# A change to a kernel

A Trainium2 kernel in raw Bass. Each change is traced through the code before it is run; then its result is given, and at the end why.

## The inputs

The reference program's inputs, by name, type and shape:

~~~text
L0_attn_hidden_states: float32 [4, 1024, 128]
L0_attn_W_in: float32 [512, 128]
L0_attn_W_out: float32 [128, 256]
L0_attn_conv_w_fwd: float32 [256, 4]
L0_attn_conv_b_fwd: float32 [256]
L0_attn_Wx_fwd: float32 [96, 256]
L0_attn_Wdt_fwd: float32 [256, 64]
L0_attn_bdt_fwd: float32 [256]
L0_attn_A_log_fwd: float32 [256, 16]
L0_attn_D_fwd: float32 [256]
L0_attn_conv_w_rev: float32 [256, 4]
L0_attn_conv_b_rev: float32 [256]
L0_attn_Wx_rev: float32 [96, 256]
L0_attn_Wdt_rev: float32 [256, 64]
L0_attn_bdt_rev: float32 [256]
L0_attn_A_log_rev: float32 [256, 16]
L0_attn_D_rev: float32 [256]
L0_ffn_weight: float32 [128, 128]
L0_ffn_ln_gamma: float32 [128]
L0_ffn_ln_beta: float32 [128]
~~~

## The kernel

This version passes the check below. Parts that the changes do not touch are left out, as marked.

~~~python
import concourse.bass as bass
from concourse import mybir
from contextlib import ExitStack
BATCH, SEQ, MODEL = 4, 1024, 128
INNER, STATES, TAPS, RANK = 256, 16, 4, 64
P = 128
DT = INNER // P
CHUNK = 512
CHUNKS = SEQ // CHUNK
TT = CHUNK // P
TILES = BATCH * SEQ // P
FWD, REV = 0, 1
GROUPS = ((FWD, 0), (FWD, 1), (REV, 1), (REV, 0))
NG = len(GROUPS)
RING = 4
QUAD, BLOCK = 4, 32
NEAR = 2
FAR = QUAD // NEAR
# ... lines 19 to 25 stand in the diff
PROJECTIONS_READ = {"z0": 6, "z1": 6, "z2": 5, "z3": 7, "h0": 4, "h1": 6}
CLOSING = {"save": 3, "start sum": 3, "gate": 2, "output": 4, "residual": 5, "mean": 6, "deviation": 6,
           "scale": 8, "keep": 9, "transpose": 10, "affine": 13, "largest": 15}
EXPS_AFTER = ((2, 4, 6, 8, 10, 14, 14, 16, 18, 24, 24, 24, 26, 28, 30, 32),
              (2, 4, 6, 8, 10, 14, 14, 16, 18, 24, 24, 24, 26, 28, 30, 32),
              (2, 4, 6, 8, 10, 14, 15, 16, 18, 20, 22, 25, 26, 28, 30, 32),
              (2, 4, 6, 8, 10, 12, 14, 16, 18, 24, 24, 25, 26, 28, 30, 32))
B_AHEAD = 3
DA_BANKS = 3
STATE_QUADS = (((0, 1, 2, 3), (0, 3, 1, 2)),) * NG
TOKEN_QUADS = ((3,),) * NG
B_QUADS = STATES // QUAD - 1
DA_SLOTS = 4
DBX_RING = 4
TOKENS_TAKEN = (10, 0)
TOKENS_SCALED = (((3, 2), (12, 13, 14, 15)), ((2, 3), (0, 1, 2, 3, 4)))
# ... lines 42 to 47 left out
NPC = sum(len(units) for units in POOL_C)
# ... lines 49 to 51 left out
EXP, SILU, SOFTPLUS = "exp_and_others", "silu_and_others", "softplus"
# ... lines 53 to 58 left out
def by_token(s, n):
    return quad_of(s, n) in TOKEN_QUADS[s]
# ... lines 61 to 63 left out
def token_half(b, s, n, e):
    return len(TOKEN_HALVES) * b + TOKEN_HALVES.index((s, n, e))
# ... lines 66 to 71 left out
def products(b, s, k, f=2):
    with_quad = [i for i in range(NG) if k in TOKEN_QUADS[i]]
    return 2 * QUAD * (2 * (len(with_quad) * b + sum(i < s for i in with_quad)) + (f if s in with_quad else 0))
def last_with(b, s, k):
    for i in range(s, s - NG - 1, -1):
        if k in TOKEN_QUADS[i % NG]:
            return (b, i) if i >= 0 else (b - 1, i + NG)
def pool_b(b, s, n=0):
    return len(POOL_UNITS) * b + sum((i, m) < (s, n) for i, m in POOL_UNITS)
# ... lines 81 to 90 left out
def vector_c(b, s, n=0):
    return NVC * b + sum(UNITS - len(POOL_C[i]) for i in range(s)) + sum(m not in POOL_C[s] for m in range(n))
def for_vector(s, n):
    return n not in POOL_C[s] or n ^ 1 not in POOL_C[s]
def c_banks(b, s, n=0):
    whole = sum(for_vector(i, m) for i in range(NG) for m in range(0, UNITS, 2))
    return (whole * b + sum(for_vector(i, m) for i in range(s) for m in range(0, UNITS, 2))
            + sum(for_vector(s, m) for m in range(0, n, 2)))
def joined(s, n):
    return n not in POOL_C[s] and n ^ 1 not in POOL_C[s]
def pool_c(b, s, n=0):
    return NPC * b + sum(len(POOL_C[i]) for i in range(s)) + sum(m in POOL_C[s] for m in range(n))
def build(nc, h, w_in, w_out, conv_w_f, conv_b_f, wx_f, wdt_f, bdt_f, alog_f, d_f,
# ... lines 104 to 111 left out
    with ExitStack() as ctx:
        def sb(name, shape, dt=f32):
            return ctx.enter_context(nc.sbuf_tensor(name, shape, dt))
# ... lines 115 to 125 left out
        wdt_t = sb("wdt_t", [P, 2, DT, P])
# ... lines 127 to 129 left out
        bdt = sb("bdt", [P, 2, DT])
# ... lines 131 to 133 left out
        neg_a = sb("neg_a", [P, DT, QUAD, 2, STATES // QUAD])
        gamma_col = sb("gamma_col", [P, 1])
        beta_col = sb("beta_col", [P, 1])
        w_raw = sb("w_raw", [P, P])
        w_q = sb("w_q", [P, P])
        h_in = sb("h_in", [P, SEQ // P, P])
        h_res = sb("h_res", [P, SEQ // P, P])[:, :, :]
        PAD = TAPS - 1
        h_t = sb("h_t", [P, PAD + SEQ + PAD])
        silu_z = sb("silu_z", [P, DT, SEQ])
        xs = sb("xs", [P, 2, DT, CHUNK])
# ... lines 145 to 151 stand in the diff
        b_rep, c_rep = bc_rep[:, :, :, 0, :], bc_rep[:, :, :, 1, :]
        dbx = sb("dbx", [P, DBX_RING, DT, CHUNK])
        hs = sb("hs", [P, RING, DT, CHUNK])
        ch = sb("ch", [P, RING, DT, CHUNK])
        carry = sb("carry", [P, 2, UNITS])
        y_fwd = sb("y_fwd", [P, DT, CHUNK])
        b_cols = sb("b_cols", [P, 2, TT, QUAD])
        dbx_tok = {3: sb("dbx_tok", [P, TT, INNER // BLOCK, FAR, BLOCK, NEAR])}
        da_sb = sb("da_sb", [P, DA_SLOTS, CHUNK])
        w_scaled = [y_fwd[:, :, :].rearrange("p a (k m) -> p (a k) m", m=P).rearrange("p (k a) m -> p k a m", a=DT),
                    silu_z[:, 1, :].rearrange("p (k a m) -> p k a m", a=DT, m=P)]
# ... lines 163 to 168 left out
        bias = sb("bias", [P, 2, TT])
# ... lines 170 to 172 left out
        half = sb("half", [P, TILES])
# ... lines 174 to 187 left out
        rstd_last = ch[:, 1, 0, 0:TILES]
        bias_last = ch[:, 1, 1, 0:TILES]
        w_q_scaled = ch[:, 2, 0, 0:P]
        x1_rows = nc.dram_tensor("x1_rows", (P, TILES, P), f32).ap()
        xn_rows = nc.dram_tensor("xn_rows", (P, (BATCH - 1) * SEQ), f32).ap()
        bc_rows = nc.dram_tensor("bc_rows", (NG, STATES, 2, CHUNK), f32).ap()
        y_ps = pb("y_ps", [P, DT, CHUNK])
        da_ps = pb("da_ps", [P, DA_BANKS, CHUNK])
        c_ps = pb("c_ps", [P, 2, CHUNK])
        pre = pb("pre", [P, CHUNK])
# ... lines 198 to 204 stand in the diff
         w_sum, w_sum_all, wq_ready, wq_scaled, bias_last_ready, clipped, out_ps, mv_last_ready,
         rstd_last_ready, final_ready, stored, g_half, last_spread, last_rstd, x1_sum, final_dve,
         dtx_t_ps, dbx_ps, xn_stored, xn_in) = [sem(n) for n in (
# ... lines 208 to 214 stand in the diff
             "w_sum w_sum_all wq_ready wq_scaled bias_last_ready clipped out_ps mv_last_ready "
             "rstd_last_ready final_ready stored g_half last_spread last_rstd x1_sum final_dve "
             "dtx_t_ps dbx_ps xn_stored xn_in").split()]
        bc_in = [[sem(f"bc_in{half}_{k}") for k in range(B_QUADS)] for half in range(2)]
        tokens_scaled = {k: sem(f"tokens_scaled{k}") for k in (3,)}
        b_cols_in = [sem(f"b_cols_in{half}") for half in range(2)]
        step_in = [sem(f"step_in{r}") for r in range(2 * DT)]
        block = ctx.enter_context(nc.Block())
        def following(b, s):
            return (b, s + 1) if s + 1 < NG else (b + 1, 0)
        def before(b, s):
            return (b, s - 1) if s else (b - 1, NG - 1)
        def prepares(prepare, b, s, n, last):
            nxt = following(b, s)
            if not (last and s == NG - 1):
                for stage, step in LATER_STAGES.items():
                    if step == n:
                        prepare(*nxt, stage)
            if not (last and s >= NG - 2):
                for stage, step in FIRST_STAGES.items():
                    if step == n:
                        prepare(*following(*nxt), stage)
# ... lines 237 to 244 left out
        def chunk_of(s):
            c = GROUPS[s][1]
            return slice(c * CHUNK, (c + 1) * CHUNK)
        def in_scan_order(ap, s):
            return ap if GROUPS[s][0] == FWD else ap[:, ::-1]
        def last_bank(j):
            return (c_ps[:, 0, :], c_ps[:, 1, :], y_ps[:, 0, :], y_ps[:, 1, :],
                    da_ps[:, 0, :], da_ps[:, 1, :], da_ps[:, 2, :], pre[:])[j]
# ... lines 253 to 262 left out
        def last_column(s):
            return CHUNK - 1 if GROUPS[s][0] == FWD else 0
        @block.sync
        def _(sp):
# ... lines 267 to 279 left out
            sp.dma_start(h_in[:, 0:TT, :], h_tiles[0][:, 0:TT, :]).then_inc(h_first_in, 16)
            sp.dma_start(h_in[:, TT:2 * TT, :], h_tiles[0][:, TT:2 * TT, :]).then_inc(h_in_ready, 16)
            per_channel(conv_b[:, FWD], conv_b_f).then_inc(conv_b_in, 16)
# ... lines 283 to 285 left out
            load_step_weights(REV)
            sp.dma_start(w_in_raw[:, DT:2 * DT, :], w_in_quarters[:, DT:2 * DT, :]).then_inc(weights_in, 16)
            for g in (FWD, REV):
                _, _, _, _, bd, al, d = directions[g]
                per_channel(bdt[:, g], bd).then_inc(dt_cols_in, 16)
                sp.dma_start(a_log[:, g], al.rearrange("(a p) n -> p a n", p=P)).then_inc(dt_cols_in, 16)
                per_channel(d_col[:, g], d).then_inc(dt_cols_in, 16)
            sp.dma_start(conv_w[:, REV], conv_w_r.rearrange("(a p) k -> p a k", p=P)).then_inc(cols_in, 16)
            per_channel(conv_b[:, REV], conv_b_r).then_inc(cols_in, 16)
            sp.dma_start(gamma_col[:], ln_gamma.rearrange("(p o) -> p o", o=1)).then_inc(cols_in, 16)
            sp.dma_start(beta_col[:], ln_beta.rearrange("(p o) -> p o", o=1)).then_inc(cols_in, 16)
            def tokens_of(b):
                return h_tiles[b] if isinstance(b, int) else h_tiles[bass.ds(b, 1)].rearrange("o p t m -> p (o t) m")
            def store_rows(b, s):
                sp.wait_ge(x_dbl_sb, NG * b + s + 1)
                sp.dma_start(bc_rows[s].rearrange("n c t -> c n t"), x_dbl[0:2 * STATES, s % 2, :]).then_inc(rows_stored, 16)
            def load_step(b, s, r):
                group = NG * b + s
                if group == 0 and r < 2:
                    sp.wait_ge(first_dtx, 1)
                else:
                    sp.wait_ge(dtx_ready, group + 1)
                if group:
                    sp.wait_ge(da_ready, 2 * (UNITS * (group - 1) + last_of_slot(r) + 1))
                    sp.wait_ge(dbx_ready, pool_b(*before(b, s), last_of_slot(r) + 1))
# ... lines 311 to 317 left out
            def load_bc(b, s, k):
                group = NG * b + s
                sp.wait_ge(rows_stored, 16 * (group + 1))
                if group >= 2:
                    sp.wait_ge(dbx_ready, pool_b(*before(b, s)))
                    sp.wait_ge(ch_pool, pool_c(*before(b, s)))
# ... lines 324 to 328 left out
            def load_b_cols(b, s):
                group = NG * b + s
                sp.wait_ge(rows_stored, 16 * (group + 1))
                if group >= 2:
                    for k in TOKEN_QUADS[s]:
                        sp.wait_ge(tokens_scaled[k], products(*last_with(*before(*before(b, s)), k), k))
                first = min(TOKEN_QUADS[s])
                rows = bc_rows[s, QUAD * first:, 0, :]
                for t in range(TT):
                    sp.dma_start(b_cols[:, s % 2, t, QUAD * (first - 3):], rows[:, t * P:(t + 1) * P].rearrange("i p -> p i"),
# ... lines 339 to 351 left out
            def batch(b, first, last):
                for s in range(NG):
# ... lines 354 to 386 left out
                    if s == 0 and not first:
# ... lines 388 to 410 left out
        def _(pool):
# ... lines 412 to 418 left out
            nc.gpsimd.memset(half[:], -0.5).then_inc(half_ready, 1)
# ... lines 420 to 430 left out
                                        b_rep[:, s % 2, k, :].unsqueeze(1).to_broadcast([P, 2, CHUNK]),
                                        ALU.mult).then_inc(dbx_ready, 1)
            def times_c(b, s, n):
                group, k = NG * b + s, quad_of(s, n)
                pool.wait_ge(bc_in[s % 2][k], FAR * 16 * (group // 2 + 1))
                pool.wait_ge(scanned, 2 * (UNITS * group + n + 1))
                if not (group == 0 and n < RING):
                    pool.wait_ge(summed, UNITS * group + n - RING + 1)
                nc.gpsimd.tensor_tensor(ch[:, n % RING], hs[:, n % RING],
                                        c_rep[:, s % 2, k, :].unsqueeze(1).to_broadcast([P, 2, CHUNK]),
# ... lines 441 to 447 stand in the diff
                        pool.wait_ge(step_in[r], 2 * FAR * 16 * q)
                nc.gpsimd.tensor_tensor(dtx, dt, xs[:, s % 2], ALU.mult).then_inc(dtx_ready, 1)
            def both_norms(e):
                pool.wait_ge(mv_ready, e + 1)
                if e:
                    pool.wait_ge(x1_ready, TT * e)
                    pool.wait_ge(xn_ready, TT * e)
                nc.gpsimd.tensor_scalar(spread_of[:, 0, :], mv[:, :, 1], LN1_EPS, None, ALU.add).then_inc(spread_ready, 1)
                nc.gpsimd.tensor_scalar(spread_of[:, 1, :], mv[:, :, 1], 1.0 + LN2_EPS, LN1_EPS * LN2_EPS,
                                        ALU.mult, ALU.add).then_inc(spread_ready, 1)
                nc.gpsimd.tensor_scalar(neg_mean[:], mv[:, :, 0], -1.0, None, ALU.mult).then_inc(spread_ready, 1)
                pool.wait_ge(spread_ready, 3 * (e + 1))
                nc.gpsimd.tensor_tensor(rstd[:].rearrange("p l t -> p (l t)"), spread_of[:].rearrange("p l t -> p (l t)"),
                                        half[:, 0:2 * TT], ALU.pow).then_inc(rstd_ready, 1)
                pool.wait_ge(rstd_ready, e + 1)
                nc.gpsimd.tensor_tensor(bias[:], rstd[:], neg_mean[:].unsqueeze(1).to_broadcast([P, 2, TT]),
                                        ALU.mult).then_inc(bias_ready, 1)
            def batch(b, first, last):
                for s in range(NG):
                    for n in range(UNITS):
# ... lines 468 to 472 left out
                        elif not (last and s == NG - 1):
                            times_b(*following(b, s), n + B_AHEAD - UNITS)
                        if n == LATER_STAGES["dtx"] and not (last and s == NG - 1):
                            times_step(*following(b, s))
                        if s == NG - 1 or (s == 0 and not first):
                            e = 2 * b if s else 2 * b - 1
                            if n == CLOSING["deviation"]:
# ... lines 480 to 482 left out
            pool.wait_ge(u_taken, 2)
            pool.wait_ge(xs_ready, 1)
            nc.gpsimd.tensor_tensor(step[:, 1, 1, :], step[:, 1, 0, :], xs[:, 0, 1, :], ALU.mult).then_inc(dtx_ready, 1)
            for n in range(B_AHEAD):
                times_b(0, 0, n)
            def last_norms():
                pool.wait_ge(last_spread, 1)
                nc.gpsimd.tensor_tensor(rstd[:, 1, :], spread_of[:, 1, :], half[:, 0:TT], ALU.pow).then_inc(last_rstd, 1)
# ... lines 491 to 493 left out
                nc.gpsimd.tensor_tensor(rstd[:, 0, :], spread_of[:, 0, :], half[:, 0:TT], ALU.pow).then_inc(rstd_ready, 1)
                pool.wait_ge(rstd_ready, 2 * BATCH)
                nc.gpsimd.tensor_tensor(bias[:, 0, :], rstd[:, 0, :], neg_mean[:], ALU.mult).then_inc(bias_ready, 1)
# ... lines 497 to 503 left out
            for c in range(len(LAST_PIECES)):
# ... lines 505 to 509 left out
                nc.gpsimd.tensor_tensor(rstd_last[:, t], mv_last[:, t, 1], half[:, t],
                                        ALU.pow).then_inc(rstd_last_ready, 1)
        @block.scalar
        def _(act):
            nc.scalar.preload_act_table_set(SILU)
            def copy_ht(b, c):
                act.wait_ge(ht_ps, CHUNKS * b + c + 1)
                bank = c_ps[:, c, :] if isinstance(b, int) and b == 0 else pre[:]
                nc.scalar.copy(h_t[:, PAD + c * CHUNK:PAD + (c + 1) * CHUNK], bank).then_inc(ht_sb, 1)
            def copy_w_conv(g, half):
                act.wait_ge(w_conv_ps, 2 * g + half + 1)
                bank = y_ps[:, half, :] if g == FWD else pre[:]
                nc.scalar.copy(w_conv[:, g, 2 * half:2 * half + 2, :].rearrange("p k e -> p (k e)"), bank).then_inc(w_conv_sb, 1)
            def copy_z(b, j):
                a, c = divmod(j, CHUNKS)
                if j == 0 and not (isinstance(b, int) and b == 0):
                    act.wait_ge(o_ps, CHUNKS * b)
                act.wait_ge(z_ps, DT * CHUNKS * b + j + 1)
                nc.scalar.copy(silu_z[:, a, c * CHUNK:(c + 1) * CHUNK], pre[:]).then_inc(z_raw, 1)
            def prepare(b, s, stage):
                q = NG * b + s
                g, c = GROUPS[s]
                par = s % 2
                zero = isinstance(q, int) and q == 0
                if stage in ("take conv0", "take conv1"):
                    a = int(stage[-1])
                    act.wait_ge(conv_ps, DT * q + a + 1)
                    if a == 0 and not (isinstance(q, int) and q < 2):
                        act.wait_ge(summed, UNITS * (q - 2) + 1)
                        act.wait_ge(dtx_ready, q - 1)
                    bank = c_ps[:, 0, :] if zero and a else pre[:]
                    nc.scalar.activation(xs[:, par, a, :], bank, ACT.Identity, bias=conv_b[:, g, a:a + 1]).then_inc(conv_sb, 1)
                if stage == "silu":
                    act.wait_ge(conv_ps, DT * (q + 1))
                    nc.scalar.activation(xs[:, par, 1, :], pre[:], ACT.Silu, bias=conv_b[:, g, 1:2]).then_inc(conv_sb, 1)
                    act.wait_ge(conv_sb, DT * q)
                    nc.scalar.activation(xs[:, par, 0, :], xs[:, par, 0, :], ACT.Silu).then_inc(xs_ready, 1)
                if stage == "copy x_dbl":
                    act.wait_ge(x_dbl_ps, q + 1)
                    if q >= 2:
                        act.wait_ge(u_ps, 2 * (q - 1))
# ... lines 551 to 571 stand in the diff
                quads, slots = order
                work = [(k, t, i) for k in quads if k in TOKEN_QUADS[s] for t in range(2) for i in range(QUAD)]
                at = slots.index(n)
                for m in range(len(work) * at // len(slots), len(work) * (at + 1) // len(slots)):
                    k, t, i = work[m]
                    if m == 0:
                        act.wait_ge(dtx_t_ps, 2 * group + f + 1)
                        act.wait_ge(b_cols_in[s % 2], 16 * TT * (group // 2 + 1))
                    if f == 0 and t == 0 and i == 0:
                        before_it = last_with(*before(b, s), k)
                        if before_it[0] >= 0:
                            act.wait_ge(dbx_ps, turned(*before_it, k))
                    nc.scalar.activation(dbx_tok[k][:, 2 * f + t, :, i // NEAR, :, i % NEAR],
                                         c_ps[:, 1, t * INNER:(t + 1) * INNER].rearrange("p (a d) -> p a d", d=BLOCK), ACT.Identity,
                                         scale=b_cols[:, s % 2, 2 * f + t, QUAD * (k - 3) + i:QUAD * (k - 3) + i + 1]
                                         ).then_inc(tokens_scaled[k], 1)
# ... lines 588 to 591 left out
            def keep_state(b, s, n):
                act.wait_ge(scanned, DT * (UNITS * (NG * b + s) + n + 2))
                nc.scalar.copy(carry[:, :, n:n + 2].rearrange("p e u -> p u e"),
                               hs[:, n % RING:n % RING + 2, :, last_column(s)]).then_inc(carried, 2)
            def normalise(b_e, h_e):
# ... lines 597 to 602 left out
                for j in range(TT):
                    nc.scalar.activation(xhat[:, j, :], resid[:, j, :], ACT.Identity, scale=rstd[:, 1, j:j + 1],
                                         bias=bias[:, 1, j:j + 1]).then_inc(xn_ready, 1)
            def keep_x1(b_e, h_e):
# ... lines 607 to 609 left out
                for j in range(TT):
                    nc.scalar.activation(xn[:, j, :], resid[:, j, :], ACT.Identity, scale=rstd[:, 0, j:j + 1],
                                         bias=bias[:, 0, j:j + 1]).then_inc(x1_ready, 1)
            def norm_out(b_e, h_e):
# ... lines 614 to 620 left out
                nc.scalar.activation(dst, pre[:], ACT.Identity,
                                     scale=gamma_col[:], bias=beta_col[:]).then_inc(xn_sb, 1)
            def batch(b, first, last):
                for s in range(NG):
                    group = NG * b + s
                    g, c = GROUPS[s]
                    if not first and s == 0:
                        nc.scalar.preload_act_table_set(EXP)
                    for n in range(UNITS):
                        for half in range(EXPS_AFTER[s][n - 1] if n else 0, EXPS_AFTER[s][n]):
                            unit, e = divmod(half, 2)
                            bank = da_ps[:, half % DA_BANKS, :]
                            if by_token(s, unit):
                                j = token_half(b, s, unit, e)
                                bank = da_sb[:, j % DA_SLOTS, :]
                                if j >= DA_SLOTS:
                                    act.wait_ge(scanned, scan_of_token_half(j - DA_SLOTS) + 1)
                            elif half >= DA_BANKS:
                                act.wait_ge(scanned, 2 * UNITS * group + half - DA_BANKS + 1)
                            elif not (first and s == 0):
                                same_bank = max(k for k in range(2 * UNITS) if k % DA_BANKS == half)
                                act.wait_ge(scanned, 2 * UNITS * (group - 1) + same_bank + 1)
                            r, k = slot_of(unit), quad_of(s, unit)
                            if place_of(unit) == 0 and e == 0:
                                act.wait_ge(step_in[r], 2 * FAR * 16 * (group + 1))
                            nc.scalar.activation(bank, dt_rep[:, r, e, :], ACT.Exp,
                                                 scale=neg_a[:, half_of(unit), 2 * (unit % 2) + e, g, k:k + 1]).then_inc(da_ready, 1)
                        if n % 2 and n >= 3 and s in (0, 2):
                            keep_state(b, s, n - 3)
                        elif n == 1 and s in (1, 3):
                            keep_state(b, s - 1, UNITS - 2)
                        if n == CLOSING["save"] and s == 1:
                            act.wait_ge(summed, UNITS * group)
                            nc.scalar.copy(y_fwd[:], y_ps[:]).then_inc(y_saved, 1)
                        if first and s == 0 and n in COPY_REV:
                            copy_w_conv(REV, COPY_REV.index(n))
                        for j in range(DT * CHUNKS):
                            if n == PROJECTIONS_READ[f"z{j}"] and s == j // 2:
                                copy_z(b, j)
                        if s == 2 and not last:
                            for c in range(CHUNKS):
                                if n == PROJECTIONS_READ[f"h{c}"]:
                                    copy_ht(b + 1, c)
                        if s == NG - 1 or (s == 0 and not first):
                            of, h_e = (b, 0) if s else (b - 1, 1)
                            if n == CLOSING["scale"]:
                                normalise(of, h_e)
                            if n == CLOSING["keep"]:
                                keep_x1(of, h_e)
                            if n == CLOSING["affine"]:
                                norm_out(of, h_e)
                        if n == CONVOLVE_READ and not (last and s >= NG - 2):
                            prepare(*following(*following(b, s)), "take conv0")
# ... lines 674 to 686 left out
            copy_w_conv(FWD, 0)
            act.wait_ge(conv_b_in, 16)
            act.wait_ge(conv_ps, 1)
            nc.scalar.activation(xs[:, 0, 0, :], pre[:], ACT.Silu, bias=conv_b[:, FWD, 0:1]).then_inc(conv_sb, 1)
# ... lines 691 to 693 left out
            nc.scalar.activation(xs[:, 0, 1, :], c_ps[:, 0, :], ACT.Silu, bias=conv_b[:, FWD, 1:2]).then_inc(xs_ready, 1)
            nc.scalar.preload_act_table_set(SOFTPLUS)
            act.wait_ge(dt_cols_in, 16 * 6)
            prepare(0, 0, "copy x_dbl")
            for a in range(DT):
                act.wait_ge(u_ps, a + 1)
                nc.scalar.activation(step[:, a, 0, :], c_ps[:, 1, :] if a else pre[:], ACT.Softplus,
                                     bias=bdt[:, FWD, a:a + 1]).then_inc(u_taken, 1)
# ... lines 702 to 704 left out
            prepare(0, 1, "take conv0")
# ... lines 706 to 712 left out
            nc.scalar.activation(xn_t[:, SEQ * (BATCH - 1):SEQ * (BATCH - 1) + CHUNK], da_ps[:, 2, :], ACT.Identity,
                                 scale=gamma_col[:], bias=beta_col[:]).then_inc(xn_sb, 1)
            act.wait_ge(bias_ready, 2 * BATCH)
            act.wait_ge(x1_stored, 16 * (2 * BATCH - 1))
            for j in range(TT):
                nc.scalar.activation(xn[:, j, :], pre[:, j * P:(j + 1) * P], ACT.Identity, scale=rstd[:, 0, j:j + 1],
                                     bias=bias[:, 0, j:j + 1]).then_inc(x1_ready, 1)
            for c in range(len(LAST_PIECES) - 1):
                act.wait_ge(bias_last_ready, c + 1)
                for j in LAST_PIECES[c]:
                    for t in range(TT):
                        m = j * TT + t
                        ins = nc.scalar.activation(z_last[:, m, :], last_bank(j)[:, t * P:(t + 1) * P], ACT.Identity,
                                                   scale=rstd_last[:, m:m + 1], bias=bias_last[:, m:m + 1])
                ins.then_inc(final_ready, 1)
        @block.vector
        def _(dve):
# ... lines 730 to 757 left out
            nc.vector.tensor_copy(w_conv[:, FWD, 2:4, :].rearrange("p k e -> p (k e)"), y_ps[:, 1, :]).then_inc(w_conv_sb, 1)
# ... lines 759 to 768 left out
            def copy_weights():
# ... lines 770 to 773 left out
                nc.vector.tensor_copy(wdt_t[:].rearrange("p g a m -> p (g a m)"), da_ps[:, 2, :]).then_inc(weights_sb, 1)
                dve.wait_ge(u_taken, 1)
                dve.wait_ge(conv_sb, 1)
                nc.vector.tensor_tensor(step[:, 0, 1, :], step[:, 0, 0, :], xs[:, 0, 0, :], ALU.mult).then_inc(first_dtx, 1)
# ... lines 778 to 792 left out
            def times_c(b, s, n):
# ... lines 794 to 798 left out
                nc.vector.tensor_tensor(ch[:, n % RING], hs[:, n % RING],
                                        c_ps[:, 0, :].unsqueeze(1).to_broadcast([P, 2, CHUNK]),
                                        ALU.mult).then_inc(ch_vector, 1)
            def times_c_pair(b, s, n):
# ... lines 803 to 807 left out
                nc.vector.tensor_tensor(ch[:, n % RING:n % RING + 2].rearrange("p u e t -> p (u e) t"),
                                        hs[:, n % RING:n % RING + 2].rearrange("p u e t -> p (u e) t"),
                                        c_ps[:, 0, :].unsqueeze(1).to_broadcast([P, 4, CHUNK]),
                                        ALU.mult).then_inc(ch_vector, 2)
            def gate(b, s):
# ... lines 813 to 822 left out
            def residual(b, h_e):
# ... lines 824 to 830 left out
                nc.vector.tensor_tensor(resid, pre[:].rearrange("p (t m) -> p t m", t=TT),
# ... lines 832 to 836 left out
            def mean(b, h_e):
# ... lines 838 to 844 left out
            def largest(b, h_e):
# ... lines 846 to 848 left out
                slot = part_max[:, e:e + 1] if isinstance(e, int) else part_max[:, bass.ds(e, 1)]
                src = xn_t[:, col:col + CHUNK] if b == BATCH - 1 else xhat_row
                nc.vector.tensor_reduce(slot, src, X, ALU.max, apply_absolute_value=True).then_inc(max_ready, 1)
            def batch(b, first, last):
                for s in range(NG):
                    group = NG * b + s
                    g, c = GROUPS[s]
                    starts = s in (0, 2)
                    for n in range(UNITS):
                        for e in range(2):
# ... lines 859 to 865 left out
                            if e == 0:
# ... lines 867 to 870 left out
                                elif group:
                                    wait_c_product(dve, *before(b, s), n - RING + UNITS)
                                if n >= RING and starts:
                                    dve.wait_ge(carried, UNITS * (2 * b + s // 2) + n - RING + 1)
                                elif n < RING and not starts:
# ... lines 876 to 885 left out
                        closing = (b, 0) if s == NG - 1 else (b - 1, 1) if s == 0 and not first else None
                        if closing and n == CLOSING["residual"]:
                            residual(*closing)
                        if closing and n == CLOSING["mean"]:
                            mean(*closing)
                        if n:
                            prev = (b, s, n - 1)
                        else:
                            prev = (*before(b, s), UNITS - 1)
                        if not (first and s == 0 and n == 0):
# ... lines 896 to 898 left out
                            elif prev[2] not in POOL_C[prev[1]]:
                                times_c(*prev)
                        if n == CLOSING["gate"] and s == 3:
                            gate(b, 2)
                        if n == CLOSING["gate"] and s == 0 and not first:
                            gate(b - 1, 3)
                        if last and s == NG - 1 and n == 11:
                            gate_half(b, 0)
                        if closing and n == CLOSING["residual"]:
                            statistics(*closing)
                        if n == CLOSING["largest"] and s == 3:
                            largest(b, 0)
                        if n == CLOSING["largest"] and s == 0 and not first:
# ... lines 912 to 916 left out
            scale_w_in(REV)
# ... lines 918 to 924 left out
            for j in range(TT):
                nc.vector.bn_stats(stats[:, j, :], pre[:, j * P:(j + 1) * P]).then_inc(stats_ready, 1)
            mean(BATCH - 1, 1)
# ... lines 928 to 931 left out
            chained(nc.vector.scalar_tensor_tensor(bias[:, 1, :], mv[:, :, 0], -1.0, rstd[:, 1, :], ALU.mult, ALU.mult))
            dve.wait_ge(xn_ps, 2 * BATCH - 1)
            for j in range(TT):
                nc.vector.tensor_scalar(xhat[:, j, :], pre[:, j * P:(j + 1) * P], rstd[:, 1, j:j + 1], bias[:, 1, j:j + 1],
# ... lines 936 to 958 left out
            def last_statistics(c):
                for j in LAST_PIECES[c]:
                    dve.wait_ge(out_ps, LAST_ORDER.index(j) + 1)
                    for m in range(TT):
                        nc.vector.bn_stats(stats_last[:, j * TT + m, :], last_bank(j)[:, m * P:(m + 1) * P]).then_inc(stats_ready, 1)
                done = sum(len(piece) for piece in LAST_PIECES[:c + 1])
# ... lines 965 to 990 left out
        def _(pe):
            pe.wait_ge(ident_ready, 1)
            def transpose_scaled(g, half):
                pe.wait_ge(scaled_ready, 2 * g + half + 1)
                bank = y_ps[:, half, :] if g == FWD else pre[:]
                for k in range(2 * half, 2 * half + 2):
                    for a in range(DT):
                        at = ((k % 2) * DT + a) * P
                        ins = nc.tensor.transpose(bank[:, at:at + P], w_scaled[g][:, k, a, :], ident[:])
                ins.then_inc(w_conv_ps, 1)
# ... lines 1001 to 1013 left out
                    nc.tensor.transpose(da_ps[:, 1, a * P:(a + 1) * P], wx_raw[:, 1, a * P:(a + 1) * P], ident[:])
                for a in range(DT):
                    ins = nc.tensor.transpose(da_ps[:, 1, (DT + a) * P:(DT + a + 1) * P], w_in_raw[:, DT + a, :], ident[:])
                ins.then_inc(weights_ps, 1)
            def wx_half(g, a):
                return w_mix_t[:, 2 + a, :] if g == FWD else wx_rev_t[:, a, :]
            def transpose_h(b, c):
                if c == 0 and isinstance(b, int) and b == 0:
                    pe.wait_ge(h_first_in, 16)
                elif c == 0 or (isinstance(b, int) and b == 0):
                    pe.wait_ge(h_in_ready, 16 * (b + 1))
# ... lines 1025 to 1031 stand in the diff
                for t in range(TT):
                    ins = nc.tensor.transpose(bank[:, t * P:(t + 1) * P], h_in[:, c * TT + t, :], ident[:])
                ins.then_inc(ht_ps, 1)
            def project_z(b, j, first=False):
                a, c = divmod(j, CHUNKS)
                if j == 0 and first:
                    pe.wait_ge(w_conv_sb, 4)
# ... lines 1039 to 1045 stand in the diff
                                 h_t[:, PAD + c * CHUNK:PAD + (c + 1) * CHUNK], start=True, stop=True).then_inc(z_ps, 1)
            def convolve(b, s, a, pre_before, taps=range(TAPS)):
                g, c = GROUPS[s]
                q = NG * b + s
                bank = pre[:]
                if a and not q:
                    bank = c_ps[:, 0, :]
                if taps[0] == 0 and a == 0:
                    pe.wait_ge(ht_sb, CHUNKS * (b + 1) if q else 1)
                    pe.wait_ge(w_conv_sb, 2 * (g + 1))
                    pe.wait_ge(*pre_before)
                elif taps[0] == 0 and q:
                    pe.wait_ge(conv_sb, DT * q)
                for k in taps:
                    at = c * CHUNK + (k if g == FWD else 2 * PAD - k)
                    ins = nc.tensor.matmul(bank, w_conv[:, g, k, a * P:(a + 1) * P], h_t[:, at:at + CHUNK],
# ... lines 1062 to 1064 left out
            def make_first_x_dbl():
                pe.wait_ge(weights_sb, 1)
                pe.wait_ge(conv_sb, 1)
                nc.tensor.matmul(pre[:], wx_half(FWD, 0), xs[:, 0, 0, :], start=True, stop=False)
                pe.wait_ge(xs_ready, 1)
                nc.tensor.matmul(pre[:], wx_half(FWD, 1), xs[:, 0, 1, :], start=False, stop=True).then_inc(x_dbl_ps, 1)
            def make_x_dbl(b, s, pre_before=None):
                g, c = GROUPS[s]
                pe.wait_ge(xs_ready, NG * b + s + 1)
                if pre_before:
                    pe.wait_ge(*pre_before)
                for a in range(DT):
                    ins = nc.tensor.matmul(pre[:], wx_half(g, a), xs[:, s % 2, a, :], start=a == 0, stop=a == DT - 1)
                ins.then_inc(x_dbl_ps, 1)
            def replicate_a():
                pe.wait_ge(dt_cols_in, 16 * 6)
                for a in range(DT):
                    for j in range(QUAD):
                        at = (QUAD * a + j) * 2 * STATES
                        ins = nc.tensor.matmul(da_ps[:, 0, at:at + 2 * STATES], spread[:, j, :], a_log[:, :, a, :], start=True, stop=True)
# ... lines 1085 to 1098 stand in the diff
                    pe.wait_ge(x_dbl_sb, group + 1)
                if n or group:
                    pe.wait_ge(ch_vector, vector_c(b, s, n))
                nc.tensor.matmul(c_ps[:, 0, :], select[:, quad_of(s, n), :], x_dbl[:, s % 2, :],
                                 start=True, stop=True).then_inc(c_ps_ready, 1)
            def add_units(b, s, n):
                wait_c_product(pe, b, s, n)
                wait_c_product(pe, b, s, n + 1)
                for m in (n, n + 1):
                    for e in range(2):
                        ins = nc.tensor.matmul(y_ps[column_block(m, e), half_of(m), :], stack[:], ch[:, m % RING, e, :],
                                               start=False, stop=place_of(m) == STATES // QUAD - 1 and s != 1)
                    ins.then_inc(summed, 1)
            def start_sum(b, s, first):
                g, c = GROUPS[s]
                if s == 0 and first:
                    pe.wait_ge(weights_sb, 2)
                    pe.wait_ge(diag_ready, 4)
                elif s == 0:
                    pe.wait_ge(g_ready, CHUNKS * b)
                elif s == 1:
                    pe.wait_ge(y_saved, b + 1)
                elif s == 3:
                    pe.wait_ge(g_ready, CHUNKS * b + 1)
                for a in range(DT):
                    nc.tensor.matmul(y_ps[:, a, :], diag_d[:, g, a, :], xs[:, s % 2, a, :], start=s != 2, stop=False)
                    if s == 3:
                        nc.tensor.matmul(y_ps[:, a, :], ident[:], y_fwd[:, a, :], start=False, stop=False)
            def output_product(b, h_e, last):
                e = 2 * b + h_e
                pe.wait_ge(g_ready, e + 1)
# ... lines 1130 to 1140 stand in the diff
                        ins = nc.tensor.matmul(pre[:, t * P:(t + 1) * P], silu_z[:, a, at:at + P],
                                               w_mix_t[:, a, :], start=a == 0, stop=a == DT - 1)
                ins.then_inc(o_ps, 1)
            def take_tokens(b, s, f):
                group = NG * b + s
                pe.wait_ge(dtx_ready, group + 1)
                if group == 0:
                    pe.wait_ge(first_dtx, 1)
                    pe.wait_ge(u_taken, 2)
                if 2 * group + f:
                    of = (b, s) if f else before(b, s)
                    for k in TOKEN_QUADS[of[1]]:
                        pe.wait_ge(tokens_scaled[k], products(*of, k, 1 if f else 2))
                for t in range(2):
                    for a in range(DT):
                        ins = nc.tensor.transpose(c_ps[:, 1, t * INNER + a * P:t * INNER + (a + 1) * P],
                                                  dtx[:, a, (2 * f + t) * P:(2 * f + t + 1) * P], ident[:])
                ins.then_inc(dtx_t_ps, 1)
            def turn_tokens(b, s, n, e):
                group = NG * b + s
                half = 2 * n + e
                pe.wait_ge(tokens_scaled[quad_of(s, n)], products(b, s, quad_of(s, n)))
                pe.wait_ge(scanned, 2 * UNITS * group + half - DA_BANKS + 1)
                at = QUAD * half_of(n) + 2 * (n % 2) + e
                for t in range(TT):
                    ins = nc.tensor.transpose(da_ps[:, half % DA_BANKS, t * P:(t + 1) * P],
                                              dbx_tok[quad_of(s, n)][:, t, at].rearrange("p h d l -> p (h d l)"), ident[:])
                ins.then_inc(dbx_ps, 1)
            def transpose_norm(b, h_e):
                e = 2 * b + h_e
                pe.wait_ge(xn_ready, TT * (e + 1))
                if isinstance(b, int) and b == BATCH - 1:
                    pe.wait_ge(resid_ready, e + 1)
                elif h_e == 0:
# ... lines 1175 to 1177 left out
                for t in range(TT):
                    ins = nc.tensor.transpose(pre[:, t * P:(t + 1) * P], xhat[:, t, :], ident[:])
                ins.then_inc(xn_ps, 1)
            def batch(b, first, last):
                before_conv = ((z_raw, DT * CHUNKS * b + 2), (z_raw, DT * CHUNKS * (b + 1)),
                               (ht_sb, CHUNKS * (b + 2)), (resid_ready, 2 * b + 1))
                before_x_dbl = ((xn_sb, 2 * b) if not first else None, None, None, (xn_sb, 2 * b + 1))
                for s in range(NG):
                    for n in range(UNITS):
# ... lines 1187 to 1191 left out
                        if not (last and s == NG - 1):
                            for a in range(DT):
                                if n == LATER_STAGES[f"u{a}"]:
                                    make_u(*following(b, s), a)
                        for k in range(TAPS):
                            if n == CONVOLVE[k] and not (last and s >= NG - 2):
                                convolve(*following(*following(b, s)), k // 2, before_conv[s], range(k % 2 * 2, k % 2 * 2 + 2))
                        if s == NG - 1 or (s == 0 and not first):
                            of, h_e = (b, 0) if s else (b - 1, 1)
                            if n == CLOSING["output"]:
                                output_product(of, h_e, last and s == NG - 1)
                            if n == CLOSING["transpose"]:
                                transpose_norm(of, h_e)
                        if first and s == 0 and n in TRANSPOSE_REV:
                            half = TRANSPOSE_REV.index(n)
                            pe.wait_ge(*((w_conv_sb, 2 + half) if half else (u_taken, 2 * 2)))
                            transpose_scaled(REV, half)
                        for j in range(DT * CHUNKS):
                            if n == PROJECTIONS[f"z{j}"] and s == j // 2:
                                project_z(b, j, first)
                        if s == 2 and not last:
                            for c in range(CHUNKS):
                                if n == PROJECTIONS[f"h{c}"]:
                                    transpose_h(b + 1, c)
                        if n == FIRST_STAGES["x_dbl"] and not (last and s >= NG - 2):
                            make_x_dbl(*following(*following(b, s)), before_x_dbl[s])
                        if n == 1 and NG * b + s:
                            add_units(*before(b, s), UNITS - 2)
                        if n == CLOSING["start sum"]:
                            start_sum(b, s, first)
# ... lines 1222 to 1248 left out
            convolve(0, 1, 0, (u_taken, 2))
# ... lines 1250 to 1253 left out
            def last_output_half(a):
# ... lines 1255 to 1258 left out
                for t in range(TT):
                    ins = nc.tensor.matmul(pre[:, t * P:(t + 1) * P], silu_z[:, a, t * P:(t + 1) * P],
# ... lines 1261 to 1272 left out
            nc.tensor.matmul(pre[:], ident[:], h_res[:, 0:TT, :].rearrange("p t m -> p (t m)"), start=True, stop=False)
# ... lines 1274 to 1293 left out
            for i, j in enumerate(LAST_ORDER):
                if j in VECTOR_CLIPS:
                    pe.wait_ge(clipped, VECTOR_CLIPS.index(j) + 1)
                else:
                    pe.wait_ge(clipped_pool, (*POOL_CLIPS[0], *POOL_CLIPS[1]).index(j) + 1)
                if j == LAST_ORDER[-1]:
                    start_last(j)
                bank = last_bank(j)
                for t in range(TT):
                    k = (j * TT + t) * P
                    ins = nc.tensor.matmul(bank[:, t * P:(t + 1) * P], xn_t[:, k:k + P], w_q_scaled, start=False, stop=t == TT - 1)
# ... lines 1305 to 1323 left out
~~~

## The check

Each version is built for the chip and then run in the instruction-level simulator with its race detector on. The run must end, and the outputs must be finite and agree with the reference within bounds. A version can fail by a data race, a semaphore race, a deadlock, NaN or inf, wrong values, a read of memory that it has not written, or a refusal by the build. The simulator fills memory that was never written with NaN and refuses most reads of bytes that still belong to an earlier tile.

## Change 1, to the kernel above

~~~diff
--- before.py
+++ after.py
@@ -19,7 +19,7 @@
 UNITS = STATES // QUAD * INNER // BLOCK // 2
 TRANSPOSE_REV, COPY_REV = (4, 5), (5, 6)
 FIRST_STAGES = {"silu": 10, "x_dbl": 13}
-LATER_STAGES = {"copy x_dbl": 0, "u0": 1, "u1": 2, "take u0": 2, "take u1": 3, "softplus": 5, "dtx": 7}
+LATER_STAGES = {"copy x_dbl": 0, "u0": 3, "u1": 4, "softplus": 5, "dtx": 7}
 CONVOLVE = (7, 7, 8, 8)
 CONVOLVE_READ = 8
 PROJECTIONS = {"z0": 6, "z1": 6, "z2": 3, "z3": 6, "h0": 3, "h1": 4}
@@ -145,7 +145,6 @@
         step = sb("step", [P, DT, 2, CHUNK])
         dt, dtx = step[:, :, 0, :], step[:, :, 1, :]
         x_dbl = sb("x_dbl", [P, 2, CHUNK])
-        u = sb("u", [P, DT, CHUNK])
         step_rep = sb("step_rep", [P, 2 * DT, 2, 2, CHUNK])
         dt_rep, dtx_rep = step_rep[:, :, :, 0, :], step_rep[:, :, :, 1, :]
         bc_rep = sb("bc_rep", [P, 2, B_QUADS, 2, CHUNK])
@@ -198,7 +197,7 @@
         (w_in_in, conv_in, w_raw_in, weights_in, dt_cols_in, cols_in, ident_zero, ident_ready, pads_ready, raw_zero, half_ready, small_dve, select_ready, weights_ps,
          weights_sb, a_ps, a_log_ready, a_exp, a_ready, diag_ready, h_in_ready, h_res_ready, ht_ps, ht_sb, z_ps,
          z_raw, silu_z_ready, scaled_ready, w_conv_ps, w_conv_sb, conv_ps, conv_sb, xs_ready, x_dbl_ps, x_dbl_sb,
-         u_ps, u_taken, dt_ready, dtx_ready, first_dtx, conv_b_in, h_first_in,
+         u_ps, u_taken, dtx_ready, first_dtx, conv_b_in, h_first_in,
          rows_stored, dbx_ready, da_ready, scanned, carried, c_ps_ready, ch_vector,
          ch_pool, summed, y_saved, g_ready, o_ps, resid_ready, stats_ready, mv_ready,
          spread_ready, rstd_ready, bias_ready, x1_ready, x1_stored, x1_in, xn_ready, xn_ps, xn_sb, max_ready, all_max, ones_ready, limits_ready, clipped_pool,
@@ -208,7 +207,7 @@
              "w_in_in conv_in w_raw_in weights_in dt_cols_in cols_in ident_zero ident_ready pads_ready raw_zero half_ready small_dve select_ready weights_ps "
              "weights_sb a_ps a_log_ready a_exp a_ready diag_ready h_in_ready h_res_ready ht_ps ht_sb z_ps "
              "z_raw silu_z_ready scaled_ready w_conv_ps w_conv_sb conv_ps conv_sb xs_ready x_dbl_ps x_dbl_sb "
-             "u_ps u_taken dt_ready dtx_ready first_dtx conv_b_in h_first_in "
+             "u_ps u_taken dtx_ready first_dtx conv_b_in h_first_in "
              "rows_stored dbx_ready da_ready scanned carried c_ps_ready ch_vector "
              "ch_pool summed y_saved g_ready o_ps resid_ready stats_ready mv_ready "
              "spread_ready rstd_ready bias_ready x1_ready x1_stored x1_in xn_ready xn_ps xn_sb max_ready all_max ones_ready limits_ready clipped_pool "
@@ -441,7 +440,7 @@
                                         ALU.mult).then_inc(ch_pool, 1)
             def times_step(b, s):
                 q = NG * b + s
-                pool.wait_ge(dt_ready, q)
+                pool.wait_ge(u_taken, 2 * (q + 1))
                 pool.wait_ge(xs_ready, q + 1)
                 if q:
                     for r in range(2 * DT):
@@ -551,21 +550,17 @@
                         act.wait_ge(rows_stored, 16 * (q - 1))
                         act.wait_ge(c_ps_ready, c_banks(*divmod(q - 1, NG)))
                     nc.scalar.copy(x_dbl[:, par, :], pre[:]).then_inc(x_dbl_sb, 1)
-                if stage in ("take u0", "take u1"):
-                    a = int(stage[-1])
-                    act.wait_ge(u_ps, 2 * q + a + 1)
-                    if q >= 2 and a == 0:
-                        act.wait_ge(dt_ready, q - 1)
-                    nc.scalar.activation(u[:, a], pre[:], ACT.Identity, bias=bdt[:, g, a:a + 1]).then_inc(u_taken, 1)
                 if stage == "softplus":
-                    act.wait_ge(u_taken, 2 * (q + 1))
                     if q:
                         for k in range(2 * DT):
                             act.wait_ge(step_in[k], 2 * FAR * 16 * q)
                         act.wait_ge(dtx_ready, q)
                         act.wait_ge(dtx_t_ps, 2 * q)
                     nc.scalar.preload_act_table_set(SOFTPLUS)
-                    nc.scalar.activation(dt, u[:], ACT.Softplus).then_inc(dt_ready, 1)
+                    for a in range(DT):
+                        act.wait_ge(u_ps, 2 * q + a + 1)
+                        nc.scalar.activation(dt[:, a], c_ps[:, 1, :] if a else pre[:], ACT.Softplus,
+                                             bias=bdt[:, g, a:a + 1]).then_inc(u_taken, 1)
                     nc.scalar.preload_act_table_set(EXP)
             def scale_tokens(b, s, f, n, order):
                 group = NG * b + s
@@ -1025,7 +1020,7 @@
                 if c == 0:
                     if not (isinstance(b, int) and b == 0):
                         pe.wait_ge(z_raw, DT * CHUNKS * b)
-                        pe.wait_ge(u_taken, 2 * (NG * b))
+                        pe.wait_ge(u_taken, 2 * (NG * b) - 1)
                 elif not (isinstance(b, int) and b == 0):
                     pe.wait_ge(ht_sb, CHUNKS * b + c)
                 bank = c_ps[:, c, :] if isinstance(b, int) and b == 0 else pre[:]
@@ -1039,7 +1034,7 @@
                 elif j == 0:
                     pe.wait_ge(resid_ready, CHUNKS * b)
                 elif j == 2:
-                    pe.wait_ge(u_taken, 2 * (NG * b + 3))
+                    pe.wait_ge(u_taken, 2 * (NG * b + 3) - 1)
                 else:
                     pe.wait_ge(z_raw, DT * CHUNKS * b + j)
                 nc.tensor.matmul(pre[:], w_z_t[:, a * P:(a + 1) * P],
@@ -1085,14 +1080,12 @@
                 ins.then_inc(a_ps, 1)
             def make_u(b, s, a):
                 q = NG * b + s
-                bank = pre[:]
                 if a == 0:
                     pe.wait_ge(x_dbl_sb, q + 1)
-                elif isinstance(q, int) and q == 0:
-                    bank = c_ps[:, 1, :]
-                else:
-                    pe.wait_ge(u_taken, 2 * q + 1)
-                nc.tensor.matmul(bank, wdt_t[:, GROUPS[s][0], a, :], x_dbl[:, s % 2, :], start=True, stop=True).then_inc(u_ps, 1)
+                elif q:
+                    for k in TOKEN_QUADS[before(b, s)[1]]:
+                        pe.wait_ge(tokens_scaled[k], products(*before(b, s), k))
+                nc.tensor.matmul(c_ps[:, 1, :] if a else pre[:], wdt_t[:, GROUPS[s][0], a, :], x_dbl[:, s % 2, :], start=True, stop=True).then_inc(u_ps, 1)
             def broadcast_c(b, s, n):
                 group = NG * b + s
                 if n == 0:
@@ -1130,11 +1123,11 @@
                 if h_e == 0 and last:
                     pe.wait_ge(u_taken, 2 * NG * BATCH)
                 elif h_e == 0:
-                    pe.wait_ge(u_taken, 2 * (NG * (b + 1) + 1))
+                    pe.wait_ge(u_taken, 2 * (NG * (b + 1) + 1) - 1)
                 elif last:
                     pe.wait_ge(xn_sb, e)
                 else:
-                    pe.wait_ge(u_taken, 2 * (NG * (b + 1) + 2))
+                    pe.wait_ge(u_taken, 2 * (NG * (b + 1) + 2) - 1)
                 for t in range(TT):
                     for a in range(DT):
                         at = (1 - h_e) * CHUNK + t * P
~~~

### Trace

1. Hunks in diff order:
 - `LATER_STAGES`: u0 moves from step 1 to 3 and u1 from 2 to 4. Both "take u" stages go. Softplus stays at 5 and dtx at 7.
 - The SBUF tile `u` (2 x 512 fp32 per partition) is removed.
 - Semaphore `dt_ready` leaves both the tuple and the name string.
 - `times_step` on Pool waits on `u_taken` >= 2(q+1).
 - The ACT softplus runs once per half, from `pre` (a=0) and `c_ps[:, 1, :]` (a=1), with bias, and increments `u_taken` each time.
 - `transpose_h`, `project_z` (j == 2) and `output_product` wait for one `u_taken` less than before.
 - `make_u` writes a=1 into c_ps bank 1 for every group, behind `tokens_scaled` where q is not 0.

2. Names and space. SBUF use falls by 4 KiB per partition. `dt_ready` leaves both lists at the same place, so the other names stay paired. Its printed uses were `times_step`, "take u" and softplus, and all of them are replaced. `u[...]` has no printed reader left. Closed.

3. Operands. The new activation reads a [128, 512] fp32 PSUM bank, adds the [128, 1] SBUF column `bdt[:, g, a:a + 1]`, and writes `dt[:, a]`, which is 512 fp32 in SBUF. The Trainium skill's "ScalarE: Activation LUTs" states func(scale*in + bias), so folding the bias in gives the same value as Identity followed by Softplus. `bdt` is loaded before `act.wait_ge(dt_cols_in, 16 * 6)` in the prologue. Legal.

4. `u_taken` arithmetic. The prologue makes counts 1 and 2 for q=0. Group q makes 2q+1 (a=0) and 2q+2 (a=1). `times_step` needs 2(q+1), so both halves are complete. For the PE waits, only the first half matters for `pre`:
 - z2 needs 2(4b+3)-1 = 2(4b+2)+1, the first half of q=4b+2.
 - `transpose_h(b+1, 0)` needs 8(b+1)-1 = 2(4b+3)+1, the first half of q=4b+3.
 - `output_product` at h_e=0 needs the first half of q=4(b+1).
 The new numbers name the right reader of `pre`.

5. Is c_ps bank 1 free when u1 is written? For q=1, `make_u(0, 1, 1)` waits for `tokens_scaled[3]` >= `products(0, 0, 3)` = 2*4*(2*0+2) = 16. That is all 16 scalings of group 0, so both token halves have been read. ACT finishes f=1 before softplus at 5. In the other direction, the next transposes into the bank, `take_tokens` of q=1, wait `dtx_ready` >= 2. Pool gives that after `u_taken` >= 4, when both softplus reads have ended. Bank 0 is used by the C products and is a different bank. No race here.

6. Is `dt` free when softplus writes it? The waits on `step_in[k]` >= 2*FAR*16*q, `dtx_ready` >= q and `dtx_t_ps` >= 2q remain ahead of both activations. Closed.

7. `u_taken` used to be raised at ACT steps 2 and 3, and is now raised at step 5. Does any ACT instruction earlier in program order need a PE result that waits on it? The places to test are those where PE waits for `u_taken` and ACT reads the result.

8. Group 2 of batch 0 (b=0, s=2), with following q=3. Before step 5 of s=2, ACT has made counts only up to q=2, that is 6.
 - PE at n=3 runs `make_u(0, 3, 0)`, then, since `PROJECTIONS["h0"]` is 3, `transpose_h(1, 0)`. It waits `z_raw` >= 4 and `pe.wait_ge(u_taken, 2 * (NG * b) - 1)` with b=1, which is 7.
 - Count 7 is the first softplus of q=3, issued by `prepares` at the step where `LATER_STAGES["softplus"]` = 5.
 - ACT at n=4: `PROJECTIONS_READ["h0"]` is 4, so `copy_ht(1, 0)` runs `act.wait_ge(ht_ps, CHUNKS * b + c + 1)`, which is 3. Batch 0's transposes supply 1 and 2. Number 3 is `transpose_h(1, 0)`'s own `ins.then_inc(ht_ps, 1)`.
 - ACT therefore waits at step 4 for PE, and PE waits at step 3 for ACT's step 5. Each sequencer runs its stream in order, so neither passes.

9. Is there another source for either count? The printed increments of `u_taken` are the prologue pair and the softplus loop. `ht_ps` is raised only in `transpose_h`. In the old code, "take u1" of q=3 stood at ACT step 3 and met 2*NG*1 = 8 before `copy_ht` at step 4. That explains why the same schedule worked. The constants `PROJECTIONS` and `PROJECTIONS_READ` are not altered. The cycle is real.

10. Does it stick earlier? The call of `prepares` on ACT is not printed, but the printed body of step n reaches `copy_w_conv` and `copy_z` before the omitted tail (lines 674 to 686).
 - Group 0, n=5: `copy_w_conv(REV, 0)` waits `w_conv_ps` >= 3, from `transpose_scaled(REV, 0)`, which PE reaches at n=4 behind `pe.wait_ge` of `(u_taken, 2 * 2)`. Count 4 is q=1's second softplus at ACT step 5. If `prepares` stands in the tail, this hangs already in group 0.
 - Group 1, n=5: `copy_z(0, 2)` waits `z_ps` >= 3, and `project_z(0, 2)` at PE n=3 waits for count 5, again made at ACT step 5. The same question of order applies.
 Step 8 needs no such assumption, since step 4 precedes step 5 wherever the call stands within a step.

11. Other places. For `output_product` at s=3, PE n=4 waits for count 9, made at ACT n=5. Its printed consumers include the residual on DVE at n=5 and ACT's `normalise` at n=8, and no printed ACT wait before n=5 needs it. In s=0 of later batches the pattern is the same. Nothing to add.

12. Ranking. The banks, values and counts of the new double read hold, and no printed access races before group 2. What fails is the placement: `u_taken` moved behind `copy_ht` in ACT's program order while PE still needs it before the transpose. This is certain on every schedule by batch 0, s=2, and probably bites sooner, at group 0 step 5. The forecast is that the run stops with PE and ACT waiting for each other.

Verdict before the run: it deadlocks (chance of passing: 3 in 100).

### Result

The version deadlocked.

~~~text
DeadlockException: Deadlock detected!
simulate(): machine quiescent with 6 timeline(s) still parked — deadlock:
  Core 0: PE waits for ACT, ACT waits for PE.
  Core 0: PE is stuck at I-6970 (EventSemaphore, just before kernel.py:994): u_taken (Sem136) is 2 and must be >= 4. ACT I-2263 (Activation, kernel.py:562) would add 1, but comes 5 instructions after I-2254, where ACT is stuck; 29 more instructions would add to it.
  Core 0: ACT is stuck at I-2254 (TensorCopy, kernel.py:521): w_conv_ps (Sem128) is 2 and must be >= 3. PE I-6974 (Matmult, kernel.py:994) would add 1, but comes 4 instructions after I-6970, where PE is stuck; 1 more instruction would add to it.
  Core 0: PL is stuck at I-984 (EventSemaphore, just before kernel.py:448): u_taken (Sem136) is 2 and must be >= 4. ACT I-2263 (Activation, kernel.py:562) would add 1, but comes 5 instructions after I-2254, where ACT is stuck; 29 more instructions would add to it.
  Core 0: DVE is stuck at I-4450 (EventSemaphore, just before kernel.py:878): dbx_ps (Sem187) is 0 and must be >= 1. PE I-6982 (Matmult, kernel.py:1159) would add 1, but comes 10 instructions after I-6970, where PE is stuck; 127 more instructions would add to it.
  Core 0: SP is stuck at I-134 (EventSemaphore, just before kernel.py:315): dtx_ready (Sem137) is 1 and must be >= 2. PL I-987 (TensorTensor, kernel.py:448) would add 1, but comes 3 instructions after I-984, where PL is stuck; 14 more instructions would add to it.
~~~

## Trying a fix

Step 10 found it: ACT's `copy_w_conv` wants `w_conv_ps` 3, PE's REV transposes want `u_taken` 4, made later in ACT's step 5. Steps 8 and 10 name h0 and z2 likewise. Every such `pre` read must follow softplus; moving REV also delays z0, z1 and h1.

~~~diff
--- before.py
+++ after.py
@@ -18,11 +18,11 @@
 FAR = QUAD // NEAR
 UNITS = STATES // QUAD * INNER // BLOCK // 2
-TRANSPOSE_REV, COPY_REV = (4, 5), (5, 6)
+TRANSPOSE_REV, COPY_REV = (5, 6), (6, 7)
 FIRST_STAGES = {"silu": 10, "x_dbl": 13}
 LATER_STAGES = {"copy x_dbl": 0, "u0": 3, "u1": 4, "softplus": 5, "dtx": 7}
 CONVOLVE = (7, 7, 8, 8)
 CONVOLVE_READ = 8
-PROJECTIONS = {"z0": 6, "z1": 6, "z2": 3, "z3": 6, "h0": 3, "h1": 4}
-PROJECTIONS_READ = {"z0": 6, "z1": 6, "z2": 5, "z3": 7, "h0": 4, "h1": 6}
+PROJECTIONS = {"z0": 6, "z1": 6, "z2": 5, "z3": 6, "h0": 5, "h1": 6}
+PROJECTIONS_READ = {"z0": 7, "z1": 7, "z2": 6, "z3": 7, "h0": 6, "h1": 7}
 CLOSING = {"save": 3, "start sum": 3, "gate": 2, "output": 4, "residual": 5, "mean": 6, "deviation": 6,
            "scale": 8, "keep": 9, "transpose": 10, "affine": 13, "largest": 15}
~~~

REV, z2 and h0 now enter `pre` at PE step 5 and leave at ACT step 6, after softplus. REV's second half, z0 and z1 drain in that order at ACT step 7, before the convolution needs the bank; h1 does too. Counts and space stay. The new risk is PE waiting at step 6 for ACT's step 7, whose `keep_state` needs scans only through unit 5. Left-out token turns or a hidden bank race are the remaining doubt. Chance of passing: 80 in 100.

The patched version passed the check.

The run confirms that the patched version passes the check as a whole, though it was not run on a chip; no hunk was tested alone. The patch cures the cycle and keeps the direct double read. "moving REV also delays z0, z1 and h1" is false for h1: h0's later copy delays it. z0 and z1 move in every batch, though only the first needs it. REV still waits for both halves where 3 would free `pre`.

## Why change 1 failed

The rule comes from the code and the message: each engine executes its waits in stream order, so an increment that stands behind a wait cannot help to satisfy it. In the passing kernel these lines were safe because "take u1" gave the second half's count at ACT step 3, ahead of the reverse copy. A chip would hang too, since the Trainium skill's "Debugging Trainium Hangs" lists an unsatisfiable set of semaphore waits as a cause.

The trace in hindsight. Step 7 asked the deciding question. Step 10 named the reported pair but left it conditional, because the ACT call of `prepares` is not printed; the result settles that order.

Step 8's cycle through `copy_ht(1, 0)` recounts correctly but was never reached in the failing run. The patched version does not have it: h0 is at 5 and its read at 6. The z2 cycle of step 10 is removed likewise. Step 11 held that "output" at 4 is harmless, and the patched version passed with it still there.

To carry over. When an increment moves to a later step of one engine's program, list every wait on that semaphore elsewhere, and check that nothing the moved engine waits for between the old and the new place depends on it, including one-off work such as the reverse weight copies.
